# A change to a kernel

A Trainium2 kernel in Tile for eight cores. Each change is traced through the code before it is run; then its result is given, and at the end why.

## The inputs

From the reference program:

~~~python
kernel_name = 'mk_adaln_ffn_d1_seqx_r4_00b0e8'
~~~

The reference program's inputs, by name, type and shape, before any split over the cores:

~~~text
x: bfloat16 [32, 64, 1024]
cond_128: bfloat16 [32, 128]
fside_S_0: bfloat16 [64]
L0_cond_weight: bfloat16 [64, 16, 9]
L0_cond_c_weight: bfloat16 [64, 128]
L0_ffn_W: bfloat16 [1024, 1024]
L0_ffn_b: bfloat16 [1024]
L0_ffn_A: bfloat16 [4, 8, 1024]
L0_ffn_Bm: bfloat16 [4, 1024, 8]
L0_ffn_Wr: bfloat16 [4, 1024]
~~~

## The kernel

This version passes the check below.

~~~python
import numpy as np
import ml_dtypes
import concourse.bass as bass
from concourse import mybir
from concourse.libnrt import (
    PhysicalAddress,
    get_dma_mask_from_physical,
    logical_to_physical_core_id,
)
BF = mybir.dt.bfloat16
F32 = mybir.dt.float32
ACTF = mybir.ActivationFunctionType
ALU = mybir.AluOpType
AX = mybir.AxisListType
POOL = mybir.EngineType.Pool
SP = mybir.EngineType.SP
L = 1024
LB = 1032
GROUPS = [list(range(8))]
NARM = 256
CW = 256
def input_shard_spec():
    pair = ("core_a", "core_b")
    every = ("core_a", "core_b", "hbm")
    return {
        "x": (pair, None, None),
        "cond_128": (every, None),
        "L0_ffn_W": ("hbm", None),
        "L0_ffn_b": ("hbm",),
        "L0_ffn_Bm": (None, "hbm", None),
    }
def route(arm, rank):
    dst = logical_to_physical_core_id(
        arm.logical - arm.logical % 8 + rank, arm.node_id_4, trn_type="TRN2")
    pa = PhysicalAddress.from_phys(dst)
    return dict(pid=pa.pnc, routing_id=pa.rid,
                dma_engine_mask=get_dma_mask_from_physical(arm.pa.phys, dst))
def kernel(tc, ins, outs):
    nc = tc.nc
    x, cond, side = ins["x"], ins["cond_128"], ins["fside_S_0"]
    cw, ccw = ins["L0_cond_weight"], ins["L0_cond_c_weight"]
    W, b, A, Bm, Wr = (ins["L0_ffn_" + k] for k in ("W", "b", "A", "Bm", "Wr"))
    out = outs[0]
    consts = np.zeros((128, 164), dtype=np.float32)
    consts[:, :128] = np.eye(128)
    for p in range(64):
        consts[p, 128 + p // 16] = 1.0
        consts[p, 132 + p % 32] = 1.0
    ctab = nc.inline_tensor(consts.astype(ml_dtypes.bfloat16), name="ctab")
    with tc.tile_pool(name="sb", bufs=1) as sb, \
            tc.tile_pool(name="ps", bufs=1, space=bass.MemoryType.PSUM) as ps:
        cst = sb.tile([128, 164], BF, name="cst")
        wn = sb.tile([64, 144], BF, name="wn")
        xs = [sb.tile([128, 2, LB], BF, name=f"xs{t}") for t in range(2)]
        xr = [sb.tile([128, 2, 512], BF, name=f"xr{s}") for s in range(2)]
        sm = sb.tile([128, 128], BF, name="sm")
        srow = sb.tile([1, 64], BF, name="srow")
        ga_n = sb.tile([36, L], BF, name="ga_n")
        b_n = sb.tile([128, 4, 4, 8], BF, name="b_n")
        bt = sb.tile([33, 512], BF, name="bt")
        wnat = [sb.tile([128, 2, L], BF, name=f"wnat{i}") for i in range(2)]
        wz = sb.tile([128, 512], BF, name="wz")
        nc.vector.memset(wz[:], 0.0)
        for t in range(2):
            nc.vector.memset(xs[t][:, :, 0:4], 0.0)
            nc.vector.memset(xs[t][:, :, 1027:1032], 0.0)
        nc.scalar.preload_act_table(ACTF.Exp)
        nc.scalar.dma_start(out=wn[:], in_=cw.rearrange("o c k -> o (c k)"))
        nc.scalar.dma_start(out=cst[:], in_=ctab[:, :])
        for arm in tc.SwitchCoreId([POOL, SP], n=NARM):
            h = arm.logical % 2
            def load_x(eng, t, gp, s):
                q = gp * 64 + s * 32
                n0 = 4 * h + 2 * t
                eng.dma_start(
                    out=xs[t][q:q + 32, :, 4 - s:1028 - s],
                    in_=x[n0:n0 + 2, gp * 32:gp * 32 + 32, :].rearrange("n c l -> c n l"))
            def load_w(i):
                nc.sync.dma_start(
                    out=wnat[i][:],
                    in_=W[i * 256:(i + 1) * 256, :].rearrange("(a p) l -> p a l", p=128))
            load_x(nc.sync, 0, 0, 0)
            load_x(nc.gpsimd, 0, 1, 0)
            load_x(nc.sync, 0, 0, 1)
            load_x(nc.gpsimd, 0, 1, 1)
            load_w(0)
            load_x(nc.sync, 1, 0, 0)
            load_x(nc.gpsimd, 1, 1, 0)
            load_x(nc.sync, 1, 0, 1)
            load_x(nc.gpsimd, 1, 1, 1)
            load_w(1)
            for s in range(2):
                g = h ^ s
                nc.sync.dma_start(
                    out=xr[s][:],
                    in_=x[4 * g:4 * g + 4, :, h * 512:(h + 1) * 512]
                    .rearrange("(t n) c l -> (n c) t l", t=2))
        nc.gpsimd.dma_start(out=sm[0:64, :], in_=ccw[:, :])
        nc.gpsimd.dma_start(out=sm[64:68, :], in_=cond[:, :])
        nc.gpsimd.dma_start(out=srow[:], in_=side.rearrange("(a c) -> a c", a=1))
        nc.gpsimd.dma_start(out=ga_n[0:32, :], in_=A.rearrange("e r i -> (e r) i"))
        nc.gpsimd.dma_start(out=ga_n[32:36, :], in_=Wr[:, :])
        nc.gpsimd.dma_start(out=b_n[:], in_=Bm.rearrange("e (p j) r -> p e j r", j=4))
        nc.gpsimd.dma_start(out=bt[32:33, :], in_=b.rearrange("(a c) -> a c", a=1))
        ident = cst[:, 0:128]
        pwarm = ps.tile([128, 512], F32, name="pwarm", tag="po", bufs=2)
        for i in range(7):
            nc.tensor.matmul(pwarm[:], wz[:, 0:128], wz[:], start=True, stop=True)
        wexp = sb.tile([64, 2, 11, 32], BF, name="wexp")
        mk32 = sb.tile([64, 4], F32, name="mk32")
        nc.vector.memset(wexp[:, :, 0], 0.0)
        nc.vector.memset(wexp[:, :, 10], 0.0)
        nc.vector.tensor_copy(mk32[:], cst[0:64, 128:132])
        wv = wn[:].rearrange("o (c k) -> o k c", k=9)
        for g in range(4):
            dst = wexp[:, g // 2, 1:10, (g % 2) * 16:(g % 2) * 16 + 16]
            if g % 2 == 0:
                nc.vector.tensor_scalar(
                    out=dst, in0=wv, scalar1=mk32[:, g:g + 1], scalar2=None, op0=ALU.mult)
            else:
                nc.scalar.activation(dst, wv, ACTF.Copy, scale=mk32[:, g:g + 1])
        pw = ps.tile([128, 10, 32], F32, name="pw", tag="pt", bufs=2)
        for gp in range(2):
            for d in range(10):
                nc.tensor.matmul(
                    pw[gp * 64:gp * 64 + 64, d, :],
                    wexp[:, gp, d:d + 2, :].rearrange("o s c -> o (s c)"),
                    cst[0:64, 132:164], start=True, stop=True)
        t2 = sb.tile([128, 6, 4, 32], BF, name="t2")
        for r in range(4):
            m0 = r // 2
            d0 = 1 - r % 2
            src = pw[:, d0:d0 + 9:2, :]
            if r % 2 == 0:
                nc.vector.tensor_copy(t2[:, m0:m0 + 5, r, :], src)
            else:
                nc.scalar.copy(t2[:, m0:m0 + 5, r, :], src)
        smT = sb.tile([128, 68], BF, name="smT")
        pm = ps.tile([128, 68], BF, name="pm", tag="pt", bufs=2)
        nc.tensor.transpose(pm[:], sm[0:68, :], cst[0:68, 0:68])
        nc.vector.tensor_copy(smT[:], pm[:])
        condb = sb.tile([128, 4, 128], BF, name="condb")
        nc.vector.tensor_copy(
            condb[:], smT[:, 64:68].unsqueeze(2).to_broadcast([128, 4, 128]))
        ones = sb.tile([1, 128], BF, name="ones")
        nc.vector.memset(ones[:], 1.0)
        pb = ps.tile([128, 4, 64], F32, name="pb", tag="pt", bufs=2)
        for n in range(4):
            nc.tensor.matmul(pb[:, n, :], condb[:, n, :], smT[:, 0:64], start=True, stop=False)
            nc.tensor.matmul(pb[:, n, :], ones[:], srow[:], start=False, stop=True)
        beta = sb.tile([128, 4, 2, 32], F32, name="beta")
        nc.vector.tensor_copy(beta[:].rearrange("p n g c -> p n (g c)"), pb[:])
        yT = [sb.tile([128, 8, 2, 2, 32], BF, name=f"yT{t}") for t in range(2)]
        yS = [sb.tile([128, 8, 128], BF, name=f"yS{t}") for t in range(2)]
        prT = [sb.tile([33, 128], BF, name=f"prT{t}") for t in range(2)]
        prS = [sb.tile([33, 128], BF, name=f"prS{t}") for t in range(2)]
        for t in range(2):
            nc.vector.memset(prT[t][32:33], 1.0)
            nc.vector.memset(prS[t][32:33], 1.0)
        gaT = sb.tile([128, 8, 36], BF, name="gaT")
        WT = sb.tile([128, 8, 4, 128], BF, name="WT")
        NCH = 512 // CW
        recv = [sb.tile([128, 8, CW], BF, name=f"rv{k}") for k in range(4 * NCH)]
        def conv(t):
            for hh in range(2):
                pc = [ps.tile([128, 4, 2, 32], F32, name=f"pc{gp}", tag=f"pc{gp}", bufs=2)
                      for gp in range(2)]
                for n in range(2):
                    for m in (1, 2, 3, 4, 0, 5):
                        for gp in range(2):
                            r0, r1 = (0, 2) if m == 0 else (2, 4) if m == 5 else (0, 4)
                            o = 512 * hh + 2 * m
                            nc.tensor.matmul(
                                pc[gp][:, r0:r1, n, :],
                                xs[t][gp * 64:gp * 64 + 64, n, o:o + 509:4],
                                t2[gp * 64:gp * 64 + 64, m, r0:r1, :],
                                start=(m == 1), stop=(m == 5), skip_group_check=True)
                for gp in range(2):
                    nc.vector.tensor_tensor(
                        out=yT[t][:, 4 * hh:4 * hh + 4, :, gp, :], in0=pc[gp][:],
                        in1=beta[:, 2 * t:2 * t + 2, gp, :].unsqueeze(1)
                        .to_broadcast([128, 4, 2, 32]),
                        op=ALU.add)
        def pos(kt):
            o = 512 * (kt // 4) + kt % 4
            return slice(o, o + 509, 4)
        def wtrans(ot):
            pt = ps.tile([128, 8, 128], BF, name="ptw", tag="pt", bufs=2)
            for kt in range(8):
                nc.tensor.transpose(pt[:, kt, :], wnat[ot // 2][:, ot % 2, pos(kt)], ident)
            nc.scalar.copy(WT[:, :, ot, :], pt[:])
        def lora_weights():
            pg = ps.tile([128, 8, 36], BF, name="pg", tag="pt", bufs=2)
            for kt in range(8):
                nc.tensor.transpose(pg[:, kt, :], ga_n[:, pos(kt)], cst[0:36, 0:36])
            nc.vector.tensor_copy(gaT[:], pg[:])
            b_p = sb.tile([128, 4, 4, 8], BF, name="b_p")
            nc.gpsimd.tensor_copy(b_p[:], b_n[:].rearrange("p e j r -> p j e r"))
            pbt = ps.tile([32, 4, 128], BF, name="pbt", tag="pt", bufs=2)
            for j in range(4):
                nc.tensor.transpose(
                    pbt[:, j, :], b_p[:, j].rearrange("p e r -> p (e r)"), ident)
            nc.scalar.copy(bt[0:32, :].rearrange("k (p j) -> k j p", j=4), pbt[:])
        def ycol(t, kt):
            return yT[t][:, kt].rearrange("p n g c -> p (n g c)")
        def gates(t):
            pg = ps.tile([128, 36], F32, name="pgt", tag="pt", bufs=2)
            for kt in range(8):
                nc.tensor.matmul(pg[:], ycol(t, kt), gaT[:, kt, :], start=(kt == 0), stop=(kt == 7))
            gs = sb.tile([128, 36], F32, name=f"gs{t}")
            nc.vector.tensor_copy(gs[:], pg[:])
            nmx = sb.tile([128, 1], F32, name=f"nmx{t}")
            nc.vector.tensor_reduce(out=nmx[:], in_=gs[:, 32:36], axis=AX.X, op=ALU.max, negate=True)
            ex = sb.tile([128, 4], F32, name=f"ex{t}")
            sme = sb.tile([128, 1], F32, name=f"sme{t}")
            nc.scalar.activation(ex[:], gs[:, 32:36], ACTF.Exp, bias=nmx[:], accum_out=sme[:])
            rs = sb.tile([128, 1], F32, name=f"rs{t}")
            nc.vector.reciprocal(rs[:], sme[:])
            gt = sb.tile([128, 4], F32, name=f"gt{t}")
            nc.vector.tensor_scalar(
                out=gt[:], in0=ex[:], scalar1=rs[:], scalar2=2.0, op0=ALU.mult, op1=ALU.mult)
            pr = sb.tile([128, 4, 8], BF, name=f"pr{t}")
            nc.vector.tensor_tensor(
                out=pr[:], in0=gs[:, 0:32].rearrange("p (e r) -> p e r", e=4),
                in1=gt[:].unsqueeze(2).to_broadcast([128, 4, 8]), op=ALU.mult)
            ppt = ps.tile([32, 128], BF, name="ppt", tag="pt", bufs=2)
            nc.tensor.transpose(ppt[:], pr[:].rearrange("p e r -> p (e r)"), ident)
            nc.vector.tensor_copy(prT[t][0:32], ppt[:])
        def ffn(k):
            tl, c = divmod(k, NCH)
            t, s = tl // 2, tl % 2
            po = ps.tile([128, CW], F32, name="po", tag="po", bufs=2)
            q = CW // 128
            for kt in range(8):
                nc.tensor.matmul(
                    po[:], yS[t][:, kt, :] if s else ycol(t, kt),
                    WT[:, kt, c * q:(c + 1) * q, :].rearrange("p a c -> p (a c)"),
                    start=(kt == 0), stop=False)
            nc.tensor.matmul(
                po[:], (prS if s else prT)[t][:], bt[:, c * CW:(c + 1) * CW],
                start=False, stop=True)
            nc.vector.tensor_tensor(
                out=recv[k][:, 0, :], in0=po[:], in1=xr[s][:, t, c * CW:(c + 1) * CW], op=ALU.add)
        ov = out.rearrange("(p g t n) c l -> (n c) p g t l", g=2, t=2, n=2)
        with tc.collective(
            replica_groups=GROUPS, sems=4 + 4 * NCH,
            shared_outs=[t_[:] for t_ in (*yS, *prS, *recv)],
        ) as cc:
            def swap(t):
                for arm in tc.SwitchCoreId([POOL], n=NARM):
                    to = route(arm, arm.logical % 8 ^ 1)
                    cc.remote_dma(
                        yS[t][:], yT[t][:].rearrange("p k n g c -> p k (n g c)"),
                        remote_sem=cc.sems[2 * t], **to)
                    cc.remote_dma(
                        prS[t][0:32], prT[t][0:32], remote_sem=cc.sems[2 * t + 1], **to)
                cc.wait_inc(cc.sems[2 * t], 16, acquire=[yS[t][:]])
                cc.wait_inc(cc.sems[2 * t + 1], 16, acquire=[prS[t][:]])
            def gather(ks):
                for arm in tc.SwitchCoreId([POOL, SP], n=NARM):
                    rank = arm.logical % 8
                    if rank == 0:
                        cc.wait_entry_barrier(synchronizes=[])
                    for k in ks:
                        tl, c = divmod(k, NCH)
                        t, s = tl // 2, tl % 2
                        sem = cc.sems[4 + k]
                        if rank == 0:
                            cc.wait_inc(sem, 80, acquire=[recv[k][:]])
                            for h in range(2):
                                o = h * 512 + c * CW
                                nc.sync.dma_start(
                                    out=ov[:, :, h ^ s, t, o:o + CW],
                                    in_=recv[k][:, h:8:2, :])
                        else:
                            cc.remote_dma(
                                recv[k][:, rank, :], recv[k][:, 0, :], remote_sem=sem,
                                **route(arm, 0))
            conv(0)
            wtrans(0)
            wtrans(1)
            lora_weights()
            gates(0)
            swap(0)
            own0 = list(range(NCH))
            ffn(0)
            wtrans(2)
            wtrans(3)
            ffn(1)
            gather(own0)
            conv(1)
            gates(1)
            swap(1)
            rest = list(range(NCH, 4 * NCH))
            for k in rest:
                ffn(k)
            gather(rest)
~~~

## The check

Each version is built for the chip and then run in the instruction-level simulator with its race detector on. The run must end, and the outputs must be finite and agree with the reference within bounds. A version can fail by a data race, a semaphore race, a deadlock, NaN or inf, wrong values, a read of memory that it has not written, or a refusal by the build. The simulator fills memory that was never written with NaN and refuses most reads of bytes that still belong to an earlier tile. Tile gives a tile its slot at its first write; tiles of one tag take their slots in the order in which the code first writes them, while other ready work may be reordered; a deadlock over slots is found when the kernel is built.

## Change 1, to the kernel above

~~~diff
--- before.py
+++ after.py
@@ -36,6 +36,9 @@
     return dict(pid=pa.pnc, routing_id=pa.rid,
                 dma_engine_mask=get_dma_mask_from_physical(arm.pa.phys, dst))
 def kernel(tc, ins, outs):
+    with tc.manual_schedule():
+        build(tc, ins, outs)
+def build(tc, ins, outs):
     nc = tc.nc
     x, cond, side = ins["x"], ins["cond_128"], ins["fside_S_0"]
     cw, ccw = ins["L0_cond_weight"], ins["L0_cond_c_weight"]
@@ -53,63 +56,75 @@
         wn = sb.tile([64, 144], BF, name="wn")
         xs = [sb.tile([128, 2, LB], BF, name=f"xs{t}") for t in range(2)]
         xr = [sb.tile([128, 2, 512], BF, name=f"xr{s}") for s in range(2)]
-        sm = sb.tile([128, 128], BF, name="sm")
-        srow = sb.tile([1, 64], BF, name="srow")
+        sm = sb.tile([64, 128], BF, name="sm")
+        cnd = sb.tile([4, 128], BF, name="cnd")
+        srow = sb.tile([128, 64], BF, name="srow")
+        ones = sb.tile([128, 128], BF, name="ones")
         ga_n = sb.tile([36, L], BF, name="ga_n")
         b_n = sb.tile([128, 4, 4, 8], BF, name="b_n")
-        bt = sb.tile([33, 512], BF, name="bt")
-        wnat = [sb.tile([128, 2, L], BF, name=f"wnat{i}") for i in range(2)]
-        wz = sb.tile([128, 512], BF, name="wz")
+        bt = sb.tile([128, 512], BF, name="bt")
+        wnat = [sb.tile([128, L], BF, name=f"wnat{i}") for i in range(4)]
+        wz = sb.tile([128, 256], BF, name="wz")
+        wexp = sb.tile([64, 2, 11, 32], BF, name="wexp")
+        mk32 = sb.tile([64, 4], F32, name="mk32")
+        prp = [sb.tile([128, 128], BF, name=f"prp{i}") for i in range(4)]
+        nc.scalar.dma_start(out=wn[:], in_=cw.rearrange("o c k -> o (c k)"))
+        nc.scalar.preload_act_table(ACTF.Exp)
+        nc.gpsimd.dma_start(out=cst[:], in_=ctab[:, :])
+        nc.gpsimd.dma_start(out=sm[:], in_=ccw[:, :])
+        nc.gpsimd.dma_start(out=cnd[:], in_=cond[:, :])
         nc.vector.memset(wz[:], 0.0)
         for t in range(2):
-            nc.vector.memset(xs[t][:, :, 0:4], 0.0)
-            nc.vector.memset(xs[t][:, :, 1027:1032], 0.0)
-        nc.scalar.preload_act_table(ACTF.Exp)
-        nc.scalar.dma_start(out=wn[:], in_=cw.rearrange("o c k -> o (c k)"))
-        nc.scalar.dma_start(out=cst[:], in_=ctab[:, :])
-        for arm in tc.SwitchCoreId([POOL, SP], n=NARM):
+            nc.vector.memset(xs[t][:, :, 0:3], 0.0)
+            nc.vector.memset(xs[t][:, :, 1028:1032], 0.0)
+            for gp in range(2):
+                nc.vector.memset(xs[t][gp * 64:gp * 64 + 32, :, 3:4], 0.0)
+                nc.vector.memset(xs[t][gp * 64 + 32:gp * 64 + 64, :, 1027:1028], 0.0)
+        nc.vector.memset(srow[:], 0.0)
+        nc.vector.memset(ones[:], 1.0)
+        nc.gpsimd.dma_start(out=srow[0:1, :], in_=side.rearrange("(a c) -> a c", a=1))
+        nc.gpsimd.dma_start(out=ga_n[0:32, :], in_=A.rearrange("e r i -> (e r) i"))
+        nc.gpsimd.dma_start(out=ga_n[32:36, :], in_=Wr[:, :])
+        nc.gpsimd.dma_start(out=b_n[:], in_=Bm.rearrange("e (p j) r -> p e j r", j=4))
+        nc.vector.memset(wexp[:, :, 0], 0.0)
+        nc.vector.memset(wexp[:, :, 10], 0.0)
+        nc.vector.memset(bt[:], 0.0)
+        for i in range(4):
+            nc.vector.memset(prp[i][:, 32:128], 0.0)
+            nc.vector.memset(prp[i][:, 32:33], 1.0)
+        nc.gpsimd.dma_start(out=bt[32:33, :], in_=b.rearrange("(a c) -> a c", a=1))
+        for arm in tc.SwitchCoreId([SP], n=NARM):
             h = arm.logical % 2
-            def load_x(eng, t, gp, s):
-                q = gp * 64 + s * 32
+            def load_x(t, s):
                 n0 = 4 * h + 2 * t
-                eng.dma_start(
-                    out=xs[t][q:q + 32, :, 4 - s:1028 - s],
-                    in_=x[n0:n0 + 2, gp * 32:gp * 32 + 32, :].rearrange("n c l -> c n l"))
+                nc.sync.dma_start(
+                    out=xs[t][:].rearrange("(g s c) n l -> g s c n l", g=2, s=2)
+                    [:, s, :, :, 4 - s:1028 - s],
+                    in_=x[n0:n0 + 2, :, :].rearrange("n (g c) l -> g c n l", g=2))
             def load_w(i):
-                nc.sync.dma_start(
-                    out=wnat[i][:],
-                    in_=W[i * 256:(i + 1) * 256, :].rearrange("(a p) l -> p a l", p=128))
-            load_x(nc.sync, 0, 0, 0)
-            load_x(nc.gpsimd, 0, 1, 0)
-            load_x(nc.sync, 0, 0, 1)
-            load_x(nc.gpsimd, 0, 1, 1)
-            load_w(0)
-            load_x(nc.sync, 1, 0, 0)
-            load_x(nc.gpsimd, 1, 1, 0)
-            load_x(nc.sync, 1, 0, 1)
-            load_x(nc.gpsimd, 1, 1, 1)
-            load_w(1)
-            for s in range(2):
+                nc.sync.dma_start(out=wnat[i][:], in_=W[i * 128:(i + 1) * 128, :])
+            def load_r(s):
                 g = h ^ s
                 nc.sync.dma_start(
                     out=xr[s][:],
                     in_=x[4 * g:4 * g + 4, :, h * 512:(h + 1) * 512]
                     .rearrange("(t n) c l -> (n c) t l", t=2))
-        nc.gpsimd.dma_start(out=sm[0:64, :], in_=ccw[:, :])
-        nc.gpsimd.dma_start(out=sm[64:68, :], in_=cond[:, :])
-        nc.gpsimd.dma_start(out=srow[:], in_=side.rearrange("(a c) -> a c", a=1))
-        nc.gpsimd.dma_start(out=ga_n[0:32, :], in_=A.rearrange("e r i -> (e r) i"))
-        nc.gpsimd.dma_start(out=ga_n[32:36, :], in_=Wr[:, :])
-        nc.gpsimd.dma_start(out=b_n[:], in_=Bm.rearrange("e (p j) r -> p e j r", j=4))
-        nc.gpsimd.dma_start(out=bt[32:33, :], in_=b.rearrange("(a c) -> a c", a=1))
+            load_x(0, 0)
+            load_x(0, 1)
+            load_w(0)
+            load_w(1)
+            load_x(1, 0)
+            load_x(1, 1)
+            load_r(0)
+            load_r(1)
+            load_w(2)
+            load_w(3)
         ident = cst[:, 0:128]
-        pwarm = ps.tile([128, 512], F32, name="pwarm", tag="po", bufs=2)
-        for i in range(7):
-            nc.tensor.matmul(pwarm[:], wz[:, 0:128], wz[:], start=True, stop=True)
-        wexp = sb.tile([64, 2, 11, 32], BF, name="wexp")
-        mk32 = sb.tile([64, 4], F32, name="mk32")
-        nc.vector.memset(wexp[:, :, 0], 0.0)
-        nc.vector.memset(wexp[:, :, 10], 0.0)
+        def warm(n):
+            pwarm = ps.tile([128, 256], F32, name="pwarm", tag="po", bufs=3)
+            for i in range(n):
+                nc.tensor.matmul(pwarm[:], wz[:, 0:128], wz[:], start=True, stop=True)
+        warm(12)
         nc.vector.tensor_copy(mk32[:], cst[0:64, 128:132])
         wv = wn[:].rearrange("o (c k) -> o k c", k=9)
         for g in range(4):
@@ -137,161 +152,174 @@
                 nc.scalar.copy(t2[:, m0:m0 + 5, r, :], src)
         smT = sb.tile([128, 68], BF, name="smT")
         pm = ps.tile([128, 68], BF, name="pm", tag="pt", bufs=2)
-        nc.tensor.transpose(pm[:], sm[0:68, :], cst[0:68, 0:68])
-        nc.vector.tensor_copy(smT[:], pm[:])
+        nc.tensor.transpose(pm[:, 64:68], cnd[:], cst[0:4, 0:4])
+        nc.tensor.transpose(pm[:, 0:64], sm[:], cst[0:64, 0:64])
         condb = sb.tile([128, 4, 128], BF, name="condb")
-        nc.vector.tensor_copy(
-            condb[:], smT[:, 64:68].unsqueeze(2).to_broadcast([128, 4, 128]))
-        ones = sb.tile([1, 128], BF, name="ones")
-        nc.vector.memset(ones[:], 1.0)
-        pb = ps.tile([128, 4, 64], F32, name="pb", tag="pt", bufs=2)
-        for n in range(4):
-            nc.tensor.matmul(pb[:, n, :], condb[:, n, :], smT[:, 0:64], start=True, stop=False)
-            nc.tensor.matmul(pb[:, n, :], ones[:], srow[:], start=False, stop=True)
+        nc.scalar.copy(condb[:], pm[:, 64:68].unsqueeze(2).to_broadcast([128, 4, 128]))
+        nc.vector.tensor_copy(smT[:, 0:64], pm[:, 0:64])
+        def bias():
+            pb = ps.tile([128, 4, 64], F32, name="pb", tag="pt", bufs=2)
+            for n in range(4):
+                nc.tensor.matmul(pb[:, n, :], condb[:, n, :], smT[:, 0:64], start=True, stop=False)
+                nc.tensor.matmul(pb[:, n, :], ones[:], srow[:], start=False, stop=True)
+            nc.vector.tensor_copy(beta[:].rearrange("p n g c -> p n (g c)"), pb[:])
         beta = sb.tile([128, 4, 2, 32], F32, name="beta")
-        nc.vector.tensor_copy(beta[:].rearrange("p n g c -> p n (g c)"), pb[:])
         yT = [sb.tile([128, 8, 2, 2, 32], BF, name=f"yT{t}") for t in range(2)]
         yS = [sb.tile([128, 8, 128], BF, name=f"yS{t}") for t in range(2)]
-        prT = [sb.tile([33, 128], BF, name=f"prT{t}") for t in range(2)]
-        prS = [sb.tile([33, 128], BF, name=f"prS{t}") for t in range(2)]
-        for t in range(2):
-            nc.vector.memset(prT[t][32:33], 1.0)
-            nc.vector.memset(prS[t][32:33], 1.0)
+        prT = [sb.tile([128, 128], BF, name=f"prT{i}") for i in range(4)]
         gaT = sb.tile([128, 8, 36], BF, name="gaT")
         WT = sb.tile([128, 8, 4, 128], BF, name="WT")
-        NCH = 512 // CW
-        recv = [sb.tile([128, 8, CW], BF, name=f"rv{k}") for k in range(4 * NCH)]
-        def conv(t):
-            for hh in range(2):
-                pc = [ps.tile([128, 4, 2, 32], F32, name=f"pc{gp}", tag=f"pc{gp}", bufs=2)
-                      for gp in range(2)]
-                for n in range(2):
-                    for m in (1, 2, 3, 4, 0, 5):
-                        for gp in range(2):
-                            r0, r1 = (0, 2) if m == 0 else (2, 4) if m == 5 else (0, 4)
-                            o = 512 * hh + 2 * m
-                            nc.tensor.matmul(
-                                pc[gp][:, r0:r1, n, :],
-                                xs[t][gp * 64:gp * 64 + 64, n, o:o + 509:4],
-                                t2[gp * 64:gp * 64 + 64, m, r0:r1, :],
-                                start=(m == 1), stop=(m == 5), skip_group_check=True)
-                for gp in range(2):
-                    nc.vector.tensor_tensor(
-                        out=yT[t][:, 4 * hh:4 * hh + 4, :, gp, :], in0=pc[gp][:],
-                        in1=beta[:, 2 * t:2 * t + 2, gp, :].unsqueeze(1)
-                        .to_broadcast([128, 4, 2, 32]),
-                        op=ALU.add)
+        recv = [sb.tile([128, 8, CW], BF, name=f"rv{k}") for k in range(8)]
+        pcs = {}
+        def conv_half(t, hh):
+            if hh == 0:
+                pcs[t] = [ps.tile([128, 2, 4, 2, 32], F32, name=f"pc{gp}", tag=f"pc{gp}", bufs=1)
+                          for gp in range(2)]
+            pc = [p_[:, hh] for p_ in pcs[t]]
+            for n in range(2):
+                for m in (1, 2, 3, 4, 0, 5):
+                    for gp in range(2):
+                        r0, r1 = (0, 2) if m == 0 else (2, 4) if m == 5 else (0, 4)
+                        o = 512 * hh + 2 * m
+                        nc.tensor.matmul(
+                            pc[gp][:, r0:r1, n, :],
+                            xs[t][gp * 64:gp * 64 + 64, n, o:o + 509:4],
+                            t2[gp * 64:gp * 64 + 64, m, r0:r1, :],
+                            start=(m == 1), stop=(m == 5), skip_group_check=True)
+            return pc
+        def conv_evac(t, hh, pc):
+            for gp in range(2):
+                nc.vector.tensor_tensor(
+                    out=yT[t][:, 4 * hh:4 * hh + 4, :, gp, :], in0=pc[gp],
+                    in1=beta[:, 2 * t:2 * t + 2, gp, :].unsqueeze(1)
+                    .to_broadcast([128, 4, 2, 32]),
+                    op=ALU.add)
         def pos(kt):
             o = 512 * (kt // 4) + kt % 4
             return slice(o, o + 509, 4)
-        def wtrans(ot):
+        def wtrans(ot, split):
             pt = ps.tile([128, 8, 128], BF, name="ptw", tag="pt", bufs=2)
             for kt in range(8):
-                nc.tensor.transpose(pt[:, kt, :], wnat[ot // 2][:, ot % 2, pos(kt)], ident)
-            nc.scalar.copy(WT[:, :, ot, :], pt[:])
-        def lora_weights():
-            pg = ps.tile([128, 8, 36], BF, name="pg", tag="pt", bufs=2)
+                nc.tensor.transpose(pt[:, kt, :], wnat[ot][:, pos(kt)], ident)
+            nc.scalar.copy(WT[:, 0:split, ot, :], pt[:, 0:split])
+            if split < 8:
+                nc.vector.tensor_copy(WT[:, split:8, ot, :], pt[:, split:8])
+        def router_weights():
+            pg = ps.tile([128, 8, 36], BF, name="pga", tag="pt", bufs=2)
             for kt in range(8):
                 nc.tensor.transpose(pg[:, kt, :], ga_n[:, pos(kt)], cst[0:36, 0:36])
-            nc.vector.tensor_copy(gaT[:], pg[:])
+            nc.scalar.copy(gaT[:], pg[:])
+        def lora_weights():
             b_p = sb.tile([128, 4, 4, 8], BF, name="b_p")
             nc.gpsimd.tensor_copy(b_p[:], b_n[:].rearrange("p e j r -> p j e r"))
-            pbt = ps.tile([32, 4, 128], BF, name="pbt", tag="pt", bufs=2)
+            pbt = ps.tile([128, 128], BF, name="pbt", tag="pt", bufs=2)
+            nc.tensor.transpose(pbt[:], b_p[:].rearrange("p j e r -> p (j e r)"), ident)
+            btv = bt[0:32, :].rearrange("k (p j) -> k j p", j=4)
             for j in range(4):
-                nc.tensor.transpose(
-                    pbt[:, j, :], b_p[:, j].rearrange("p e r -> p (e r)"), ident)
-            nc.scalar.copy(bt[0:32, :].rearrange("k (p j) -> k j p", j=4), pbt[:])
-        def ycol(t, kt):
-            return yT[t][:, kt].rearrange("p n g c -> p (n g c)")
-        def gates(t):
-            pg = ps.tile([128, 36], F32, name="pgt", tag="pt", bufs=2)
+                nc.scalar.activation(btv[:, j], pbt[32 * j:32 * j + 32, :], ACTF.Copy, scale=2.0)
+        def ycol(tl, kt):
+            t = tl // 2
+            return yS[t][:, kt, :] if tl % 2 else yT[t][:, kt].rearrange("p n g c -> p (n g c)")
+        def gates(tl):
+            pg = ps.tile([128, 36], F32, name="pgt", tag="pg", bufs=1)
             for kt in range(8):
-                nc.tensor.matmul(pg[:], ycol(t, kt), gaT[:, kt, :], start=(kt == 0), stop=(kt == 7))
-            gs = sb.tile([128, 36], F32, name=f"gs{t}")
-            nc.vector.tensor_copy(gs[:], pg[:])
-            nmx = sb.tile([128, 1], F32, name=f"nmx{t}")
-            nc.vector.tensor_reduce(out=nmx[:], in_=gs[:, 32:36], axis=AX.X, op=ALU.max, negate=True)
-            ex = sb.tile([128, 4], F32, name=f"ex{t}")
-            sme = sb.tile([128, 1], F32, name=f"sme{t}")
-            nc.scalar.activation(ex[:], gs[:, 32:36], ACTF.Exp, bias=nmx[:], accum_out=sme[:])
-            rs = sb.tile([128, 1], F32, name=f"rs{t}")
+                nc.tensor.matmul(pg[:], ycol(tl, kt), gaT[:, kt, :], start=(kt == 0), stop=(kt == 7))
+            nmx = sb.tile([128, 1], F32, name=f"nmx{tl}")
+            nc.vector.tensor_reduce(out=nmx[:], in_=pg[:, 32:36], axis=AX.X, op=ALU.max, negate=True)
+            ex = sb.tile([128, 4], F32, name=f"ex{tl}")
+            sme = sb.tile([128, 1], F32, name=f"sme{tl}")
+            nc.scalar.activation(ex[:], pg[:, 32:36], ACTF.Exp, bias=nmx[:], accum_out=sme[:])
+            rs = sb.tile([128, 1], F32, name=f"rs{tl}")
             nc.vector.reciprocal(rs[:], sme[:])
-            gt = sb.tile([128, 4], F32, name=f"gt{t}")
-            nc.vector.tensor_scalar(
-                out=gt[:], in0=ex[:], scalar1=rs[:], scalar2=2.0, op0=ALU.mult, op1=ALU.mult)
-            pr = sb.tile([128, 4, 8], BF, name=f"pr{t}")
-            nc.vector.tensor_tensor(
-                out=pr[:], in0=gs[:, 0:32].rearrange("p (e r) -> p e r", e=4),
-                in1=gt[:].unsqueeze(2).to_broadcast([128, 4, 8]), op=ALU.mult)
-            ppt = ps.tile([32, 128], BF, name="ppt", tag="pt", bufs=2)
-            nc.tensor.transpose(ppt[:], pr[:].rearrange("p e r -> p (e r)"), ident)
-            nc.vector.tensor_copy(prT[t][0:32], ppt[:])
-        def ffn(k):
-            tl, c = divmod(k, NCH)
-            t, s = tl // 2, tl % 2
-            po = ps.tile([128, CW], F32, name="po", tag="po", bufs=2)
-            q = CW // 128
+            nc.vector.scalar_tensor_tensor(
+                out=prp[tl][:, 0:32].rearrange("p (e r) -> p e r", e=4),
+                in0=pg[:, 0:32].rearrange("p (e r) -> p e r", e=4), scalar=rs[:],
+                in1=ex[:].unsqueeze(2).to_broadcast([128, 4, 8]), op0=ALU.mult, op1=ALU.mult)
+        def ptrans(tl):
+            ppt = ps.tile([128, 128], BF, name="ppt", tag="pt", bufs=2)
+            nc.tensor.transpose(ppt[:], prp[tl][:], ident)
+            nc.vector.tensor_copy(prT[tl][:], ppt[:])
+        pos_ = {}
+        def base(k):
+            tl, c = k % 4, k // 4
+            po = pos_[k] = ps.tile([128, CW], F32, name="po", tag="po", bufs=3)
             for kt in range(8):
                 nc.tensor.matmul(
-                    po[:], yS[t][:, kt, :] if s else ycol(t, kt),
-                    WT[:, kt, c * q:(c + 1) * q, :].rearrange("p a c -> p (a c)"),
+                    po[:], ycol(tl, kt),
+                    WT[:, kt, c * 2:(c + 1) * 2, :].rearrange("p a c -> p (a c)"),
                     start=(kt == 0), stop=False)
+        def fin(k):
+            tl, c = k % 4, k // 4
+            po = pos_.pop(k)
             nc.tensor.matmul(
-                po[:], (prS if s else prT)[t][:], bt[:, c * CW:(c + 1) * CW],
-                start=False, stop=True)
+                po[:], prT[tl][:], bt[:, c * CW:(c + 1) * CW], start=False, stop=True)
             nc.vector.tensor_tensor(
-                out=recv[k][:, 0, :], in0=po[:], in1=xr[s][:, t, c * CW:(c + 1) * CW], op=ALU.add)
+                out=recv[k][:, 0, :], in0=po[:],
+                in1=xr[tl % 2][:, tl // 2, c * CW:(c + 1) * CW], op=ALU.add)
         ov = out.rearrange("(p g t n) c l -> (n c) p g t l", g=2, t=2, n=2)
         with tc.collective(
-            replica_groups=GROUPS, sems=4 + 4 * NCH,
-            shared_outs=[t_[:] for t_ in (*yS, *prS, *recv)],
+            replica_groups=GROUPS, sems=10,
+            shared_outs=[t_[:] for t_ in (*yS, *recv)],
         ) as cc:
-            def swap(t):
-                for arm in tc.SwitchCoreId([POOL], n=NARM):
-                    to = route(arm, arm.logical % 8 ^ 1)
-                    cc.remote_dma(
-                        yS[t][:], yT[t][:].rearrange("p k n g c -> p k (n g c)"),
-                        remote_sem=cc.sems[2 * t], **to)
-                    cc.remote_dma(
-                        prS[t][0:32], prT[t][0:32], remote_sem=cc.sems[2 * t + 1], **to)
-                cc.wait_inc(cc.sems[2 * t], 16, acquire=[yS[t][:]])
-                cc.wait_inc(cc.sems[2 * t + 1], 16, acquire=[prS[t][:]])
-            def gather(ks):
-                for arm in tc.SwitchCoreId([POOL, SP], n=NARM):
+            def exchange(t, ks):
+                for arm in tc.SwitchCoreId([POOL, SP] if ks else [POOL], n=NARM):
                     rank = arm.logical % 8
                     if rank == 0:
                         cc.wait_entry_barrier(synchronizes=[])
                     for k in ks:
-                        tl, c = divmod(k, NCH)
-                        t, s = tl // 2, tl % 2
-                        sem = cc.sems[4 + k]
+                        tl, c = k % 4, k // 4
+                        sem = cc.sems[2 + k]
                         if rank == 0:
                             cc.wait_inc(sem, 80, acquire=[recv[k][:]])
                             for h in range(2):
                                 o = h * 512 + c * CW
                                 nc.sync.dma_start(
-                                    out=ov[:, :, h ^ s, t, o:o + CW],
+                                    out=ov[:, :, h ^ (tl % 2), tl // 2, o:o + CW],
                                     in_=recv[k][:, h:8:2, :])
                         else:
                             cc.remote_dma(
                                 recv[k][:, rank, :], recv[k][:, 0, :], remote_sem=sem,
                                 **route(arm, 0))
-            conv(0)
-            wtrans(0)
-            wtrans(1)
+                    if t is not None:
+                        cc.remote_dma(
+                            yS[t][:], yT[t][:].rearrange("p k n g c -> p k (n g c)"),
+                            remote_sem=cc.sems[t], **route(arm, rank ^ 1))
+                if t is not None:
+                    cc.wait_inc(cc.sems[t], 16, acquire=[yS[t][:]])
+            pc = conv_half(0, 0)
+            bias()
+            conv_evac(0, 0, pc)
+            conv_evac(0, 1, conv_half(0, 1))
+            exchange(0, [])
+            router_weights()
+            wtrans(0, 5)
+            gates(0)
+            wtrans(1, 5)
             lora_weights()
-            gates(0)
-            swap(0)
-            own0 = list(range(NCH))
-            ffn(0)
-            wtrans(2)
-            wtrans(3)
-            ffn(1)
-            gather(own0)
-            conv(1)
+            base(0)
+            ptrans(0)
+            fin(0)
+            pc = conv_half(1, 0)
+            conv_evac(1, 0, pc)
+            conv_evac(1, 1, conv_half(1, 1))
+            exchange(1, [0])
             gates(1)
-            swap(1)
-            rest = list(range(NCH, 4 * NCH))
-            for k in rest:
-                ffn(k)
-            gather(rest)
+            base(1)
+            wtrans(2, 8)
+            ptrans(1)
+            fin(1)
+            gates(2)
+            base(2)
+            wtrans(3, 8)
+            ptrans(2)
+            fin(2)
+            gates(3)
+            base(3)
+            base(4)
+            fin(4)
+            ptrans(3)
+            fin(3)
+            for k in (5, 6, 7):
+                base(k)
+                fin(k)
+            exchange(None, [1, 2, 4, 3, 5, 6, 7])
~~~

### Trace

1. The hunks, in the diff's order.
- `tc.manual_schedule()` wraps a new `build`.
- Tiles: `sm` loses the cond rows to `cnd` [4,128]; `srow`, `ones` and `bt` grow to 128 partitions; `wnat` becomes four tiles; `wz` has 256 columns; `prp` is new.
- Memsets of the `xs` edges, `srow`, `ones`, `bt`, `prp`; small loads go to the Pool queue.
- `load_x` joins both `gp` halves; `load_w` and `load_r` are plain; the switch is SP only.
- `warm`, tag `po`, now with bufs=3.
- Two transposes into `pm`; `bias()` is postponed.
- Conv: one `pc0` and one `pc1` tile hold both halves, bufs=1.
- `wtrans` splits its evacuation; `pbt` comes from one transpose.
- `gates` runs per `tl` and reads PSUM directly; `ptrans`, `base` and `fin` are new.
- `prS` goes; semaphores become 10; swap and gather merge into `exchange`, and the call order changes.

2. PSUM banks. `pc0` holds 2·4·2·32 = 512 fp32, one bank; `pc1` takes one, `pt` two (`ptw` is 8·128·2 = 2048 B), `po` three, `pg` one. The sum is 8 of 8.

3. Is every `xs` byte that conv reads written? For s=0 the load covers columns 4..1027, for s=1 columns 3..1026. The memsets cover 0..2 and 1028..1031 everywhere, column 3 on partitions 0–31 and 64–95, and column 1027 on 32–63 and 96–127. The last conv read, hh=1 and m=5, starts at 522 and reaches 1030. Load and memset partition these columns without overlap.

4. The joined load: `"(g s c) n l -> g s c n l"` then `[:, s, :, :, 4 - s:1028 - s]`. The destination is [2, 32, 2, 1024], with g stepping 64 rows and c one row; the source is [2, 32, 2, 1024] in g, c, n, l. As flat element addresses, g=1, s=1, c=31 is partition 127, paired with channel 63. The mapping is right. Does dim 0 alone carry the partitions? It does not: c is a later dim that steps whole partitions. The Trainium skill's DMA page warns that on the chip such a pattern builds and runs but mis-addresses, except for a destination walked through a DGE shape register. The printed lines do not show how this DMA is lowered, nor whether the simulator follows flat addressing. This stays open as the main risk.

5. Small operands. The `pm` transposes write columns 64:68 and 0:64, both even counts at 4-byte starts. `condb` reads 64:68 and `smT[:, 0:64]` is the only part read later. `srow` is zero but for row 0, so 128 rows of `ones` add side once. `beta` is bound before `bias()` is called, and `bias()` precedes the first `conv_evac`.

6. Conv in a shared bank. In each half, n=0 starts at m=1 and finishes at m=5 before n=1 starts, so a start clears bits only over finished groups. Could half 1 of TensorE collide with VectorE reading half 0? `conv_evac(0, 0, pc)` is issued before `conv_half(0, 1)`, and Tile serializes two engines on one bank of a tensor. The start of half 1 clears bits, not data. `pc0` and `pc1` keep the two row tiles in separate banks. For t=1 the single slot frees after `conv_evac(0, 1, ...)`, already issued.

7. LoRA and gates. `pbt` row 32j+8e+r goes to `btv[:, j]` at rows 8e+r, the earlier layout. `scale=2.0` replaces the factor 2 dropped from `gt`; doubling is exact in bf16. The bias row 32 of `bt` is written by its DMA after the zero memset and is not scaled. `prp` columns 32:128 are zero, then column 32 is one, so transposed row 32 of `prT` selects the bias. Rows 33..127 are zero on both sides. `scalar_tensor_tensor` has one PSUM tensor, `pg`, with `ex` in SBUF, which meets the one-PSUM-input rule; its output `prp` is in SBUF.

8. FFN indices. `tl = k % 4`, `c = k // 4`. k=0 reads `WT` slices 0:2, made by `wtrans(0, 5)` and `wtrans(1, 5)`: ScalarE writes kt 0..4 and VectorE 5..7. k=4 reads 2:4 after `wtrans(2, 8)` and `wtrans(3, 8)`. k=7 has tl=3, c=1, and uses `yS[1]`, `xr[1][:, 1]` and output `tl // 2` = 1. `tl // 2` and `tl % 2` match the former t and s; only the numbering of k changes.

9. Slots in written order. `po` has at most 3 and 4 live together (`base(3)`, `base(4)`, `fin(4)`, then `fin(3)`), within three. `pt` tiles are each evacuated before the second successor's first write. `pg` is free after the `scalar_tensor_tensor` of the previous `gates`. No cycle appears.

10. The removed `prS` exchange. Its wait `cc.sems[2 * t + 1]` goes with its buffer; `gates(1)` and `gates(3)` now compute from `yS`. `gates(1)` follows `exchange(0, [])`, whose `wait_inc(cc.sems[0], 16, acquire=[yS[0][:]])` orders it; `gates(3)` follows the wait on `sems[1]`. Semaphores 0, 1 and 2..9 fill `sems=10`, one per payload.

11. Can the cores lock? In `exchange(0, [])` each core sends before it waits for its partner. `lora_weights` then uses Pool after that wait, and of the `yT` and `yS` tiles `fin(0)` needs only own `yT[0]`. In `exchange(1, [0])` rank 0 waits for 80 on `sems[2]` before sending `yS[1]`; the others send `recv[0]` before waiting for `sems[1]`, so rank 1 feeds rank 0 first. The final list `[1, 2, 4, 3, 5, 6, 7]` matches completion order, 4 before 3, on every rank. The count 80 is unchanged, with the same seven senders. Rank 0 now also meets `wait_entry_barrier` in `exchange(0, [])`; nothing before it on any core depends on rank 0.

12. Weighing. Values, slots, banks and semaphores close by steps 5 to 11. The riskiest access is `load_x`: its flat addresses, with the edge memsets, cover the bytes conv reads, but step 4's warning is not closed by a printed line. If the simulator honoured dim 0 only, conv would read unwritten `xs` partitions, failure G. The forecast is a pass, with that as the principal doubt.

Verdict before the run: it passes the check (chance of passing: 62 in 100).

### Result

The version read memory that it had not written, or went out of bounds.

~~~text
concourse.bass_interp.WorkerFailure: Worker process crashed during simulation: 1 (exit code 1), 2 (exit code 1), 3 (exit code 1), 4 (exit code 1), 5 (exit code 1), 6 (exit code 1), 7 (exit code 1), 8 (exit code 1)
Worker 1 raised ValueError: xs0_104: access pattern [[132096, 2], [1032, 64], [1, 1024]] at element offset 4, with 2-byte elements, spans bytes [8, 132088) of each partition, counted from the tensor's first byte there, but the tensor's bytes there are [0, 4128). On trn2 a run past the end does not wrap into the next partition: it lands on whatever is allocated after the tensor in the same one. Keep the access inside the tensor, or allocate one tensor that covers the whole range
(The other workers' errors are in this exception's `raised`, and on stderr.)
~~~

## Trying a fix

Step 4 left this open. A row of `xs` has 2·1032 = 2064 elements, so the g step is 64·2064 = 132096, and c by n merges into [1032, 64], which crosses partitions outside dim 0. One DMA per `gp` puts the 32 partitions back in dim 0.

~~~diff
--- before.py
+++ after.py
@@ -98,8 +98,9 @@
             def load_x(t, s):
                 n0 = 4 * h + 2 * t
-                nc.sync.dma_start(
-                    out=xs[t][:].rearrange("(g s c) n l -> g s c n l", g=2, s=2)
-                    [:, s, :, :, 4 - s:1028 - s],
-                    in_=x[n0:n0 + 2, :, :].rearrange("n (g c) l -> g c n l", g=2))
+                for gp in range(2):
+                    q = gp * 64 + s * 32
+                    nc.sync.dma_start(
+                        out=xs[t][q:q + 32, :, 4 - s:1028 - s],
+                        in_=x[n0:n0 + 2, gp * 32:gp * 32 + 32, :].rearrange("n c l -> c n l"))
             def load_w(i):
                 nc.sync.dma_start(out=wnat[i][:], in_=W[i * 128:(i + 1) * 128, :])
~~~

Each destination now starts at partition 0, 32, 64 or 96 and covers 32 partitions in dim 0, with columns inside the row of 1032. The four loads of each `xs` tile and the edge memsets still meet without overlap. SP issues four more DMAs, no tile grows, and every other SBUF side of a DMA keeps its partitions in dim 0. The crash came early enough to hide a later fault in `exchange` or in the manual order, which is the remaining doubt. Chance of passing: 82 in 100.

The patched version passed the check.

The run confirms that the loads stay inside each partition once c has dim 0 to itself, and that no second fault stops the check; the patched version was not run on a chip. The patch cures the fault. It gives up the joining of both `gp` halves in one DMA, while the SP-only switch and the rest of the change stay.

## Why change 1 failed

Only dim 0 of an SBUF access pattern selects partitions, by the Trainium skill's DMA page and by the message. Before the change, `xs[t][q:q + 32, :, 4 - s:1028 - s]` kept c in dim 0 and only n and l behind it.

A chip would be harmed (not run): the same page says this form builds, runs and puts data in unrelated SBUF bytes, as measured on trn2.

The trace in hindsight. Step 4 went wrong in how it closed. It called the flat mapping "right", then stated that c "is a later dim that steps whole partitions", cited the page's warning and left the point open. Step 12 forecast a pass on it. The one exemption, a destination walked through a DGE shape register, has no support in the printed lines, which show a plain `nc.sync.dma_start`. Writing out the steps and counts and holding them against the 4128-byte row would have settled it.

Step 3 relied on the same flat addressing when it counted the loaded columns as written. Step 12 relied on it again, and it placed the possible failure at a conv read of unwritten partitions; the message refuses the load's own access pattern instead.

Step 11 is also false in part. It had rank 0 wait for 80 before sending `yS[1]`, and Pool work held after a wait. By default `cc.wait_inc` executes nothing; later accesses to the acquired buffers wait. Its no-deadlock conclusion does not need those waits, and the patched version ran to its end.

To carry over. When the SBUF side of a DMA goes through a `rearrange` that splits the partition axis, as in a merge of per-block DMAs, write out the [step, count] list: if the dims after dim 0 together reach past the end of the tensor's row, the access leaves the tensor's bytes in the partition, even though the flat addresses look right. A merged dim can hide this behind a step smaller than a row, as [1032, 64] does here. A destination walked through a DGE shape register is exempt.
